# A change to a kernel

A Trainium2 kernel in raw Bass. Each change is traced through the code before it is run; then its result is given, and at the end why.

## The inputs

From the reference program:

~~~python
kernel_name = 'mk_adj_preln_d2_adj_r2_700eb2'
~~~

The reference program's inputs, by name, type and shape:

~~~text
x: float32 [6144, 128]
adj: float32 [6144, 6144]
L0_gnn_u: float32 [6144, 2]
L0_gnn_W1: float32 [128, 128]
L0_gnn_b1: float32 [128]
L0_gnn_W2: float32 [128, 128]
L0_gnn_b2: float32 [128]
L0_gnn_Wg: float32 [256, 128]
L0_gnn_bg: float32 [128]
L0_gnn_Wn: float32 [128, 2]
L0_gnn_bn: float32 [2]
L0_gnn_g_in: float32 [128]
L0_gnn_b_in: float32 [128]
L0_gnn_g_out: float32 [128]
L0_gnn_b_out: float32 [128]
L1_gnn_W: float32 [128, 128]
L1_gnn_b: float32 [128]
L1_gnn_a_s: float32 [128, 1]
L1_gnn_a_r: float32 [128, 1]
~~~

## The kernel

This version passes the check below. Parts that the changes do not touch are left out, as marked.

~~~python
from contextlib import ExitStack
# ... lines 2 to 8 stand in the diff
AX = mybir.AxisListType
P = 128
# ... lines 11 to 17 stand in the diff
class Steps:
    def __init__(self, sem, names):
        self.sem, self.names = sem, list(names)
        assert len(set(self.names)) == len(self.names)
    def at(self, n, name):
        return n * len(self.names) + self.names.index(name) + 1
    def all(self, rounds):
        return rounds * len(self.names)
# ... lines 26 to 29 left out
def per_tile(stat, width):
    return stat.unsqueeze(2).broadcast_to([stat.shape[0], stat.shape[1], width])
def per_column(row, tiles):
    return row.unsqueeze(1).broadcast_to([row.shape[0], tiles, row.shape[1]])
def build(nc, x, adj, u, W1, b1, W2, b2, Wg, bg, Wn, bn, g_in, b_in, g_out, b_out, W, b, a_s, a_r, out):
    N, D = x.shape
    NT = N // P
    GT = 4
    NG = NT // GT
    CW = 1024
    NC = N // CW
    SLOTS0 = 3
    UB = 2
    UC = CW // P // UB
    UG = NC * UC
    PW = GT * P
    PTL = CW // P
    NP = NT // PTL
    HALF = N // 2
    SLOTS1 = 4
    VB = 6
    VU = NT // VB
    NQ = NT // 2
    NI = NT // SLOTS1
    assert D == P and NC % SLOTS0 == 0 and UG % 2 == 0 and NP == NC and VU == 8 and NC * CW == N
    with ExitStack() as ctx:
        def sb(name, shape, dt=F32):
# ... lines 57 to 64 stand in the diff
        r_col = sb("r_col", [P, GT])
        gate = sb("gate", [P, NT])
        ident = sb("ident", [P, P])
        wcat = sb("wcat", [P, 2, 2 * P])
        wn_sb = sb("wn_sb", [P, 2])
        wT = sb("wT", [P, P])
        wraw = sb("wraw", [P, P])
        bcat = sb("bcat", [P, 2 * P])
        rows = sb("rows", [P, 7, P])
        ROW = {n: rows[:, i, :] for i, n in enumerate(("b2", "g_in", "b_in", "g_out", "b_out", "b", "a_s"))}
        ar_row = sb("ar_row", [P, P])
        bn_row = sb("bn_row", [P, 2])
        noise = sb("noise", [P, NT, 2])
        lstat = sb("lstat", [P, 10, PTL])
# ... lines 79 to 111 stand in the diff
        oT = sb("oT", [P, 2 * P])
        x1_in = sb("x1_in", [P, 2, P])
        fin = sb("fin", [P, 2, P])
        psum = ctx.enter_context(nc.psum_tensor("psum", [P, 8 * BANK], F32))
        def bank(i, n=1):
            return psum[:, i * BANK:(i + n) * BANK]
        turning0 = [bank(0, 2), bank(2, 2)]
        acc0 = bank(4)
        ep = [bank(5), bank(6), bank(7)]
        turning1 = [bank(0, 3), bank(3, 3)]
        acc1 = [bank(6)[:, 0:2 * P], bank(7)[:, 0:2 * P]]
        final = [bank(6)[:, 2 * P:4 * P], bank(7)[:, 2 * P:4 * P]]
        carry = nc.dram_tensor("carry", (N, 3 * P), F32, kind="Internal").ap()
        x_mid = nc.dram_tensor("x_mid", (N, D), F32, kind="Internal").ap()
        def by_tile(a):
            return a.rearrange("(t p) d -> p t d", p=P)
        consts_in = sem("consts_in")
# ... lines 129 to 146 stand in the diff
            *(f"gpre{t}" for t in range(GT)), *(f"view2_{t}" for t in range(GT)),
            "gap", "one_plus", "sigmoid", "mixed", "fused", "resid",
            *ln_vector_steps("out"), "normed", "scaled", "shifted", "x_mid",
            *ln_vector_steps("next"), "h1", "H", "Hs", "s", "Hr", "r", "r_wide"])
        epi_act = Steps(sem("epi_act"), ["exp", *ln_scalar_steps("out"), *ln_scalar_steps("next"), "h1T", "r_row"])
        epi_pe = Steps(sem("epi_pe"), ["mix01", "mix23", "turn", "H", "r_row"])
        carry_loaded = sem("carry_loaded")
        x_mid_stored = sem("x_mid_stored")
# ... lines 155 to 168 stand in the diff
        waits_met = sem("waits_met")
        def met(engine):
            engine.sem_inc(waits_met, 1)
        def at_slot(i, s):
            return i + s // SLOTS1, s % SLOTS1
        block = ctx.enter_context(nc.Block())
        @block.sync
        def _(sp):
            def load_piece(n):
                if n >= 2:
                    sp.wait_ge(piece_vec.sem, piece_vec.at(n - 2, "center_x"))
                sp.dma_start(tiles(x8[n % 2], PTL), by_tile(x)[:, n * PTL:(n + 1) * PTL, :]).then_inc(x_loaded[n % 2], 16)
            def store_carry(n):
                sp.wait_ge(piece_vec.sem, piece_vec.at(n, "mix3"))
                sp.dma_start(by_tile(carry)[:, n * PTL:(n + 1) * PTL, :], carry8).then_inc(carry_stored, 16)
# ... lines 184 to 222 left out
            sp.wait_ge(carry_stored, 16 * NP)
# ... lines 224 to 230 left out
            adj_tiles = adj.rearrange("(t p) c -> t p c", p=P)
            def load_half(k, s, c):
                sp.dma_start(slot[s][:, c * HALF:(c + 1) * HALF],
                             adj_tiles[k, :, c * HALF:(c + 1) * HALF]).then_inc(half_full[s][c], 16)
            for s in range(SLOTS1):
                if s == 0:
# ... lines 237 to 246 stand in the diff
                for q in range(2):
                    for c in range(2):
                        sp.wait_ge(probs_turned, (2 * i + q - 2) * VU + (c + 1) * (VU // 2))
                        for s in (2 * q, 2 * q + 1):
                            load_half(SLOTS1 * i + s, s, c)
        @block.gpsimd
        def _(pool):
# ... lines 254 to 257 left out
            pool.wait_ge(x_mid_stored, 16 * NG)
# ... lines 259 to 267 left out
        def _(act):
            def ln_scalar(steps, vec, n, tag, src, dst, stat):
                act.wait_ge(vec.sem, vec.at(n, f"center_{tag}"))
                act.activation(dst, src, ACT.Square).then_inc(steps.sem, 1)
                act.wait_ge(vec.sem, vec.at(n, f"power_{tag}"))
                act.activation(stat[3], stat[2], ACT.Ln, scale=1.0 / D, bias=eps[:, 0:1]).then_inc(steps.sem, 1)
                act.wait_ge(steps.sem, steps.at(n, f"log_{tag}"))
                act.activation(stat[4], stat[3], ACT.Exp, scale=-0.5).then_inc(steps.sem, 1)
            act.preload_act_table_set(TABLES)
            act.wait_ge(noise_vec.sem, noise_vec.at(0, "clipped"))
            act.activation(noise[:], noise[:], ACT.Ln).then_inc(noise_act.sem, 1)
            act.wait_ge(noise_act.sem, noise_act.at(0, "log"))
            act.activation(noise[:], noise[:], ACT.Ln, scale=-1.0, bias=eps[:, 1:2]).then_inc(noise_act.sem, 1)
# ... lines 281 to 289 stand in the diff
                        act.activation(xnT8[:, i * BANK:(i + 1) * BANK], ep[i], ACT.Copy).then_inc(piece_act.sem, 1)
                def exps():
                    act.wait_ge(piece_vec.sem, piece_vec.at(n, "zsub"))
                    act.activation(zbuf[:, 1], zbuf[:, 0], ACT.Exp).then_inc(piece_act.sem, 1)
                return [norms_x, norms_h, copies, exps]
            def evacuate(g, v, first):
                n = g * UG + v
# ... lines 297 to 303 stand in the diff
            estat = [lstat[:, i, 0:GT] for i in range(10)]
            def epi_exp(g):
                act.wait_ge(epi_vec.sem, epi_vec.at(g, f"view2_{GT - 1}"))
                act.activation(fg, fg, ACT.Exp, scale=-1.0).then_inc(epi_act.sem, 1)
            def epi_turn(g):
                act.wait_ge(epi_pe.sem, epi_pe.at(g, "turn"))
                act.activation(h1T, ep[2], ACT.Copy).then_inc(epi_act.sem, 1)
            def epi_r(g):
# ... lines 312 to 335 stand in the diff
                        f()
            copy_acc(NG - 1)
# ... lines 338 to 350 stand in the diff
                n = (2 * i + s // 2) * VU + v
# ... lines 352 to 376 stand in the diff
            pe.wait_ge(consts_in, 16 * 16)
            pe.transpose(ep[2][:, P:2 * P], wraw[:], ident[:]).then_inc(wT_turned, 1)
            def piece_turn(n):
                pe.wait_ge(piece_vec.sem, piece_vec.at(n, "xn"))
                for i in range(2):
                    if n >= 1:
                        pe.wait_ge(piece_vec.sem, piece_vec.at(n - 1, f"mix{2 + i}"))
                    for t in range(4):
                        mm = pe.transpose(ep[i][:, t * P:(t + 1) * P], tiles(xn8, PTL)[:, 4 * i + t, :], ident[:])
                    mm.then_inc(piece_pe.sem, 1)
            def piece_logits(n):
                if n == 0:
                    pe.wait_ge(wT_ready, 1)
                pe.wait_ge(piece_act.sem, piece_act.at(n, "xnT1"))
                for t in range(PTL):
                    mm = pe.matmul(ep[2][:, 2 * t:2 * t + 2], xnT8[:, t * P:(t + 1) * P], wn_sb[:], start=True, stop=True)
                mm.then_inc(piece_pe.sem, 1)
            def piece_mix(n):
                for i in range(4):
                    if i >= 2:
                        pe.wait_ge(piece_vec.sem, piece_vec.at(n, f"mix{i - 2}"))
                    for t in range(2):
                        mm = pe.matmul(ep[i % 2][:, t * 2 * P:(t + 1) * 2 * P], xnT8[:, (2 * i + t) * P:(2 * i + t + 1) * P],
                                       wcat[:, 0, :], start=True, stop=True)
                    mm.then_inc(piece_pe.sem, 1)
            def turn(g, v, first):
                n = g * UG + v
                c, w = v // UC, v % UC
                s = c % SLOTS0
# ... lines 406 to 412 stand in the diff
                                          ring[s][:, t, (w * UB + j) * P:(w * UB + j + 1) * P], ident[:])
# ... lines 414 to 427 stand in the diff
                    pe.wait_ge(acc_copied, g + 1)
                    pe.wait_ge(piece_vec.sem, piece_vec.all(NP))
                for t in range(2):
                    mm = pe.matmul(ep[i][:, t * 2 * P:(t + 1) * 2 * P], rawT[:, (2 * i + t) * P:(2 * i + t + 1) * P],
                                   wcat[:, 1, :], start=True, stop=True)
                mm.then_inc(epi_pe.sem, 1)
            def epi_turn(g):
                pe.wait_ge(epi_vec.sem, epi_vec.at(g, "h1"))
                for t in range(GT):
                    mm = pe.transpose(ep[2][:, t * P:(t + 1) * P], h1[:, t * P:(t + 1) * P], ident[:])
                mm.then_inc(epi_pe.sem, 1)
            def epi_h(g):
                pe.wait_ge(epi_act.sem, epi_act.at(g, "h1T"))
                for t in range(GT):
                    mm = pe.matmul(ep[0][:, t * P:(t + 1) * P], h1T[:, t * P:(t + 1) * P], wT[:], start=True, stop=True)
                mm.then_inc(epi_pe.sem, 1)
            def epi_r(g):
                pe.wait_ge(epi_vec.sem, epi_vec.at(g, "r_wide"))
                for t in range(GT):
                    mm = pe.matmul(ep[1][:, t * P:(t + 1) * P], dlt[:, t * P:(t + 1) * P], ident[:], start=True, stop=True)
                mm.then_inc(epi_pe.sem, 1)
            def epilogue(g):
                return {0: [lambda: epi_mix(g, 0), lambda: epi_mix(g, 1)], 14: [lambda: epi_turn(g)],
                        16: [lambda: epi_h(g)], 20: [lambda: epi_r(g)]}
            piece_turn(0)
# ... lines 453 to 464 stand in the diff
                    turn(g, v, False)
                    if v == 0:
                        gather(g - 1, UG - 1, False)
                    else:
                        gather(g, v - 1, False)
                    for f in todo.get(v - 1, []):
# ... lines 471 to 475 left out
            def turn1(q, qs, v, first):
# ... lines 477 to 479 left out
                if not (first and v < 2):
                    pe.wait_ge(probT_ready[v % 2], q * (VU // 2) + v // 2)
                for j in range(VB):
                    for t in range(2):
                        mm = pe.transpose(turning1[v % 2][:, (2 * j + t) * P:(2 * j + t + 1) * P],
                                          slot[2 * qs + t][:, (v * VB + j) * P:(v * VB + j + 1) * P], ident[:])
                mm.then_inc(probs_turned, 1)
            def gather1(q, qs, v):
                pe.wait_ge(probT_ready[v % 2], q * (VU // 2) + v // 2 + 1)
                for j in range(VB):
                    blk = v * VB + j
                    mm = pe.matmul(acc1[qs], feats[:, blk, :], probT[v % 2][:, j * 2 * P:(j + 1) * 2 * P],
# ... lines 492 to 498 stand in the diff
            def pair(q, qs, first):
                for v in range(VU):
                    turn1(q, qs, v, first)
                    if v == 0 and not first:
                        gather1(q - 1, 1 - qs, VU - 1)
                    if v >= 1:
# ... lines 505 to 507 left out
            pe.wait_ge(epi_vec.sem, epi_vec.all(NG))
            pe.wait_ge(epi_act.sem, epi_act.all(NG))
# ... lines 510 to 517 left out
        def _(vec):
            def ln_vector(steps, acts, n, tag, src, center, sq_, stat, tl, ready=None):
                ssum, nmean, power, _, seed, var, s2, s2v, fix, rstd = stat
                def done(name):
                    vec.wait_ge(steps.sem, steps.at(n, name))
                vec.tensor_reduce(ssum, src, AX.X, ALU.add).then_inc(steps.sem, 1)
                done(f"sum_{tag}")
                vec.tensor_scalar(nmean, ssum, -1.0 / D, None, ALU.mult).then_inc(steps.sem, 1)
                done(f"mean_{tag}")
                vec.tensor_tensor(tiles(center, tl), src, per_tile(nmean, D), ALU.add).then_inc(steps.sem, 1)
                vec.wait_ge(acts.sem, acts.at(n, f"square_{tag}"))
                vec.tensor_reduce(power, tiles(sq_, tl), AX.X, ALU.add).then_inc(steps.sem, 1)
                done(f"power_{tag}")
                vec.tensor_scalar(var, power, 1.0 / D, LN_EPS, ALU.mult, ALU.add).then_inc(steps.sem, 1)
                vec.wait_ge(acts.sem, acts.at(n, f"seed_{tag}"))
                vec.tensor_tensor(s2, seed, seed, ALU.mult).then_inc(steps.sem, 1)
                done(f"seed2_{tag}")
                vec.tensor_tensor(s2v, s2, var, ALU.mult).then_inc(steps.sem, 1)
                done(f"seed2var_{tag}")
                vec.tensor_scalar(fix, s2v, -0.5, 1.5, ALU.mult, ALU.add).then_inc(steps.sem, 1)
# ... lines 538 to 566 stand in the diff
                if n == 0:
# ... lines 568 to 573 stand in the diff
                vec.tensor_tensor(z, ep[2][:, 0:2 * PTL].rearrange("p (t k) -> p t k", k=2),
                                  noise[:, n * PTL:(n + 1) * PTL, :], ALU.add).then_inc(ps.sem, 1)
                done("z")
                vec.tensor_tensor(zmax, z[:, :, 0], z[:, :, 1], ALU.max).then_inc(ps.sem, 1)
                done("zmax")
                vec.tensor_tensor(z, z, per_tile(zmax, 2), ALU.subtract).then_inc(ps.sem, 1)
                vec.wait_ge(piece_act.sem, piece_act.at(n, "exp"))
                vec.tensor_tensor(esum, e[:, :, 0], e[:, :, 1], ALU.add).then_inc(ps.sem, 1)
                done("esum")
                vec.reciprocal(erec, esum).then_inc(ps.sem, 1)
                done("erec")
                vec.tensor_tensor(p1, e[:, :, 1], erec, ALU.mult).then_inc(ps.sem, 1)
                vec.tensor_tensor(hard, z[:, :, 1], z[:, :, 0], ALU.is_gt).then_inc(ps.sem, 1)
                done("hard")
                vec.tensor_tensor(ysum, hard, p1, ALU.add).then_inc(ps.sem, 1)
# ... lines 589 to 605 stand in the diff
            def epi_view2(g):
                es = epi_vec
                vec.wait_ge(carry_loaded, 32 * (g + 1))
                for t in range(GT):
                    if t % 2 == 0:
                        vec.wait_ge(epi_pe.sem, epi_pe.at(g, ("mix01", "mix23")[t // 2]))
                    ps = ep[t // 2][:, (t % 2) * 2 * P:(t % 2) * 2 * P + P]
                    vec.scalar_tensor_tensor(tiles(fg)[:, t, :], ps, gate[:, bass.ds(g * GT + t, 1)],
                                             carry_in[:, t, 0:P], ALU.mult, ALU.add).then_inc(es.sem, 1)
                for t in range(GT):
                    ps = ep[t // 2][:, (t % 2) * 2 * P + P:(t % 2 + 1) * 2 * P]
                    vec.scalar_tensor_tensor(tiles(v2)[:, t, :], ps, gate[:, bass.ds(g * GT + t, 1)],
                                             ROW["b2"], ALU.mult, ALU.add).then_inc(es.sem, 1)
            def epi_fuse(g):
                es = epi_vec
                def done(name):
                    vec.wait_ge(es.sem, es.at(g, name))
# ... lines 623 to 630 left out
            def epi_resid(g):
                es = epi_vec
                def done(name):
                    vec.wait_ge(es.sem, es.at(g, name))
# ... lines 635 to 641 left out
            def epi_x_mid(g):
                es = epi_vec
                def done(name):
                    vec.wait_ge(es.sem, es.at(g, name))
                vec.tensor_tensor(tiles(y), tiles(dlt), per_tile(estat[9], D), ALU.mult).then_inc(es.sem, 1)
                done("normed")
                vec.tensor_tensor(tiles(y), tiles(y), per_column(ROW["g_out"], GT), ALU.mult).then_inc(es.sem, 1)
                done("scaled")
                vec.tensor_tensor(tiles(y), tiles(y), per_column(ROW["b_out"], GT), ALU.add).then_inc(es.sem, 1)
                done("shifted")
                vec.tensor_tensor(y, y, x_in, ALU.add).then_inc(es.sem, 1)
                done("x_mid")
            def epi_norm_next(g):
                es = epi_vec
                ln_vector(es, epi_act, g, "next", tiles(y), dlt, sq, estat, GT)
                vec.scalar_tensor_tensor(tiles(h1), tiles(dlt), 0.0, per_tile(estat[9], D),
                                         ALU.max, ALU.mult).then_inc(es.sem, 1)
            def epi_heads(g):
                es = epi_vec
# ... lines 661 to 666 stand in the diff
                vec.tensor_tensor(tiles(fg), H, per_column(ROW["a_s"], GT), ALU.mult).then_inc(es.sem, 1)
                done("Hs")
                vec.tensor_reduce(s_col[:, bass.ts(g, GT)], tiles(fg), AX.X, ALU.add).then_inc(es.sem, 1)
                vec.tensor_tensor(tiles(v2), H, per_column(ar_row[:], GT), ALU.mult).then_inc(es.sem, 1)
                done("Hr")
# ... lines 672 to 686 stand in the diff
            epi_fuse(NG - 1)
            epi_resid(NG - 1)
            epi_norm_out(NG - 1)
            epi_x_mid(NG - 1)
            epi_norm_next(NG - 1)
            epi_heads(NG - 1)
            def score(i, s, c, first):
# ... lines 694 to 717 stand in the diff
                vec.tensor_reduce(rinv[:], sums[:, 2 * qs:2 * qs + 2, :], AX.X, ALU.add).then_inc(fv.sem, 1)
                vec.wait_ge(fv.sem, fv.at(q, "total"))
                vec.reciprocal(rinv[:], rinv[:]).then_inc(fv.sem, 1)
                vec.wait_ge(fv.sem, fv.at(q, "rinv"))
                vec.wait_ge(fin_turned, q + 1)
                vec.wait_ge(xm_loaded, 16 * (q + 1))
                vec.tensor_tensor(fin[:], tiles(final[qs], 2), per_tile(rinv[:], P), ALU.mult).then_inc(fv.sem, 1)
                vec.wait_ge(fv.sem, fv.at(q, "scaled"))
                vec.tensor_tensor(fin[:], fin[:], x1_in[:], ALU.add).then_inc(fv.sem, 1)
            def step(i, s, first):
# ... lines 728 to 749 stand in the diff
        'L1_gnn_W', 'L1_gnn_b', 'L1_gnn_a_s', 'L1_gnn_a_r']
def kernel(**inputs):
    import numpy as _np
    import concourse.bacc as _bacc
    from concourse import mybir as _mybir
# ... lines 755 to 765 left out
~~~

## The check

Each version is built for the chip and then run in the instruction-level simulator with its race detector on. The run must end, and the outputs must be finite and agree with the reference within bounds. A version can fail by a data race, a semaphore race, a deadlock, NaN or inf, wrong values, a read of memory that it has not written, or a refusal by the build. The simulator fills memory that was never written with NaN and refuses most reads of bytes that still belong to an earlier tile.

## Change 1, to the kernel above

~~~diff
--- before.py
+++ after.py
@@ -2,7 +2,7 @@
 import concourse.bass as bass
 from concourse import mybir
 F32 = mybir.dt.float32
-BF16 = mybir.dt.bfloat16
+F32R = mybir.dt.float32r
 U8 = mybir.dt.uint8
 ALU = mybir.AluOpType
 ACT = mybir.ActivationFunctionType
@@ -11,7 +11,8 @@
 BANK = 512
 U_FLOOR = 1e-10
 LN_EPS = 1e-5
-NEG = -9000000000000000.0
+UNIT = 2.0 ** -53
+STEEP = -3.0e38
 LOWEST = -3.0e38
 SLOPE = 0.2
 TABLES = "natural_log_exp_and_others"
@@ -57,8 +58,6 @@
             return ctx.enter_context(nc.sbuf_tensor(name, shape, dt))
         def sem(name):
             return ctx.enter_context(nc.semaphore(name))
-        stage = sb("stage", [P, SLOTS1 * N])
-        work = sb("work", [P, 11264])
         feats = sb("feats", [P, NT, D])
         r_row = sb("r_row", [P, N])
         s_col = sb("s_col", [P, NT])
@@ -79,33 +78,35 @@
         zbuf = sb("zbuf", [P, 2, PTL, 2])
         zstat = sb("zstat", [P, 6, PTL])
         eps = sb("eps", [P, 2])
-        ring = [stage[:, s * GT * CW:(s + 1) * GT * CW].rearrange("p (t c) -> p t c", t=GT) for s in range(SLOTS0)]
-        xg0 = SLOTS0 * GT * CW
-        gated = stage[:, xg0:xg0 + NT * D].rearrange("p (t d) -> p t d", t=NT)
-        e0 = xg0 + NT * D
-        carry_in = stage[:, e0:e0 + GT * 3 * P].rearrange("p (t d) -> p t d", t=GT)
-        e0 += GT * 3 * P
-        def epi(i):
-            return stage[:, e0 + i * PW:e0 + (i + 1) * PW]
+        ones = sb("ones", [P, 1])
         def tiles(a, n=GT):
             return a.rearrange("p (t d) -> p t d", t=n)
-        x_in, rawT, fg, v2, dlt, y, sq, h1, h1T = (epi(i) for i in range(9))
-        assert e0 + 9 * PW <= SLOTS1 * N
-        turned = [work[:, i * UB * PW:(i + 1) * UB * PW] for i in range(2)]
-        w0 = 2 * UB * PW
-        PX = PTL * D
-        def piece(i, n=1):
-            return work[:, w0 + i * PX:w0 + (i + n) * PX]
-        x8 = [piece(0), piece(1)]
-        c8, sq8, xn8, xnT8 = piece(2), piece(3), piece(4), piece(5)
-        carry8 = piece(6, 3).rearrange("p (t d) -> p t d", t=PTL)
-        assert w0 + 9 * PX <= 11264
+        with ExitStack() as l0:
+            def sb0(name, shape, dt=F32):
+                return l0.enter_context(nc.sbuf_tensor(name, shape, dt))
+            ring_mem = sb0("ring_mem", [P, SLOTS0 * GT * CW])
+            ring = [ring_mem[:, s * GT * CW:(s + 1) * GT * CW].rearrange("p (t c) -> p t c", t=GT)
+                    for s in range(SLOTS0)]
+            gated_hi = sb0("gated_hi", [P, NT, D], F32R)
+            gated_lo = sb0("gated_lo", [P, NT, D], F32R)
+            turned_hi = [sb0(f"turned_hi{i}", [P, UB * PW], F32R) for i in range(2)]
+            turned_lo = [sb0(f"turned_lo{i}", [P, UB * PW], F32R) for i in range(2)]
+            PX = PTL * D
+            scratch = sb0("scratch", [P, 7 * PX])
+        x8 = [scratch[:, i * PX:(i + 1) * PX] for i in range(2)]
+        xn8, sq8 = (scratch[:, i * PX:(i + 1) * PX] for i in (2, 3))
+        xnT8 = sq8
+        carry8 = tiles(scratch[:, 4 * PX:7 * PX], PTL)
+        carry_in = tiles(scratch[:, 0:GT * 3 * P])
+        e0 = GT * 3 * P
+        x_in, rawT, fg, v2, dlt, y, sq, h1, h1T = (scratch[:, e0 + i * PW:e0 + (i + 1) * PW] for i in range(9))
+        assert e0 + 9 * PW <= 7 * PX
+        stage = sb("stage", [P, SLOTS1 * N])
         slot = [stage[:, s * N:(s + 1) * N] for s in range(SLOTS1)]
-        mbias = [work[:, i * HALF // 2:(i + 1) * HALF // 2].bitcast(BF16) for i in range(2)]
-        p0 = HALF
-        probT = [work[:, p0 + i * VB * 2 * P:p0 + (i + 1) * VB * 2 * P] for i in range(2)]
-        assert p0 + 4 * VB * P <= 11264
+        probT = [sb(f"probT{i}", [P, VB * 2 * P]) for i in range(2)]
+        mask = [sb(f"mask{i}", [P, HALF], U8) for i in range(2)]
         maxes = sb("maxes", [P, 2])
+        top = sb("top", [P, 1])
         negmax = sb("negmax", [P, SLOTS1])
         sums = sb("sums", [P, SLOTS1, 2])
         rinv = sb("rinv", [P, 2])
@@ -129,18 +130,20 @@
         noise_in = sem("noise_in")
         x_loaded = [sem("x_loaded0"), sem("x_loaded1")]
         ident_ready = sem("ident_ready")
-        noise_vec = Steps(sem("noise_vec"), ["eps_log", "eps_ln", "clipped", "bias"])
+        noise_vec = Steps(sem("noise_vec"), ["eps_log", "eps_ln", "one", "clipped", "bias"])
         noise_act = Steps(sem("noise_act"), ["log", "loglog"])
+        attend_ready = sem("attend_ready")
         wT_turned, wT_ready = sem("wT_turned"), sem("wT_ready")
         piece_vec = Steps(sem("piece_vec"), [
             *ln_vector_steps("x"), "h", *ln_vector_steps("h"), "normed", "scaled", "xn",
-            "z", "zmax", "zsub", "esum", "erec", "p1", "hard", "y", "gate", "gated", "mix0", "mix1", "mix2", "mix3"])
+            "z", "zmax", "zsub", "esum", "erec", "p1", "hard", "y", "gate", "gated", "hi", "lo", "mix0", "mix1", "mix2", "mix3"])
         piece_act = Steps(sem("piece_act"), [*ln_scalar_steps("x"), *ln_scalar_steps("h"), "xnT0", "xnT1", "exp"])
         piece_pe = Steps(sem("piece_pe"), ["turn0", "turn1", "logits", "mix0", "mix1", "mix2", "mix3"])
         carry_stored = sem("carry_stored")
         chunk_full = [sem(f"chunk_full{s}") for s in range(SLOTS0)]
         blocks_turned = sem("blocks_turned")
-        turned_ready = [sem("turned_ready0"), sem("turned_ready1")]
+        lo_ready = [sem("lo_ready0"), sem("lo_ready1")]
+        hi_ready = [sem("hi_ready0"), sem("hi_ready1")]
         unit_summed = sem("unit_summed")
         acc_copied = sem("acc_copied")
         epi_vec = Steps(sem("epi_vec"), [
@@ -155,14 +158,15 @@
         half_full = [[sem(f"half_full{s}_{c}") for c in range(2)] for s in range(SLOTS1)]
         leaky_ready = sem("leaky_ready")
         mask_ready = sem("mask_ready")
+        sums_copied = sem("sums_copied")
         product_ready = sem("product_ready")
         half_max = sem("half_max")
-        max_ready = sem("max_ready")
+        top_ready, max_ready = sem("top_ready"), sem("max_ready")
         exp_done = sem("exp_done")
         probs_turned = sem("probs_turned")
         probT_ready = [sem("probT_ready0"), sem("probT_ready1")]
         probs_summed = sem("probs_summed")
-        fin_vec = Steps(sem("fin_vec"), ["oT", "total", "rinv", "scaled", "out"])
+        fin_vec = Steps(sem("fin_vec"), ["total", "rinv", "scaled", "out"])
         fin_turned = sem("fin_turned")
         xm_loaded = sem("xm_loaded")
         out_stored = sem("out_stored")
@@ -237,10 +241,6 @@
                     sp.wait_ge(blocks_turned, NG * UG)
                 if s == 2:
                     sp.wait_ge(unit_summed, NG * UG)
-                    sp.wait_ge(epi_vec.sem, epi_vec.all(NG))
-                    sp.wait_ge(epi_act.sem, epi_act.all(NG))
-                    sp.wait_ge(epi_pe.sem, epi_pe.all(NG))
-                    sp.wait_ge(x_mid_stored, 16 * NG)
                 for c in range(2):
                     load_half(s, s, c)
             with sp.Fori(1, NI) as i:
@@ -281,9 +281,9 @@
             def piece_steps(n):
                 st = [lstat[:, i, :] for i in range(10)]
                 def norms_x():
-                    ln_scalar(piece_act, piece_vec, n, "x", c8, sq8, st)
+                    ln_scalar(piece_act, piece_vec, n, "x", xn8, sq8, st)
                 def norms_h():
-                    ln_scalar(piece_act, piece_vec, n, "h", c8, sq8, st)
+                    ln_scalar(piece_act, piece_vec, n, "h", xn8, sq8, st)
                 def copies():
                     for i in range(2):
                         act.wait_ge(piece_pe.sem, piece_pe.at(n, f"turn{i}"))
@@ -297,7 +297,7 @@
                 act.wait_ge(blocks_turned, n + 1)
                 if not (first and v < 2):
                     act.wait_ge(unit_summed, n - 1)
-                act.activation(turned[v % 2], turning0[v % 2], ACT.Copy).then_inc(turned_ready[v % 2], 1)
+                act.activation(turned_hi[v % 2][:], turning0[v % 2], ACT.Copy).then_inc(hi_ready[v % 2], 1)
             def copy_acc(g):
                 act.wait_ge(unit_summed, (g + 1) * UG)
                 act.activation(rawT, acc0, ACT.Copy).then_inc(acc_copied, 1)
@@ -312,24 +312,24 @@
                 act.wait_ge(epi_pe.sem, epi_pe.at(g, "r_row"))
                 act.activation(r_row[:, bass.ts(g, PW)], ep[1], ACT.Copy).then_inc(epi_act.sem, 1)
             def epilogue(g):
-                return {1: [lambda: epi_exp(g)],
-                        5: [lambda: ln_scalar(epi_act, epi_vec, g, "out", dlt, sq, estat)],
-                        11: [lambda: ln_scalar(epi_act, epi_vec, g, "next", dlt, sq, estat)],
+                return {3: [lambda: epi_exp(g)],
+                        6: [lambda: ln_scalar(epi_act, epi_vec, g, "out", dlt, sq, estat)],
+                        12: [lambda: ln_scalar(epi_act, epi_vec, g, "next", dlt, sq, estat)],
                         15: [lambda: epi_turn(g)],
                         21: [lambda: epi_r(g)]}
             for f in piece_steps(0):
                 f()
             for c in range(NC):
-                nxt = piece_steps(c + 1) if c + 1 < NP else []
+                norms_x, norms_h, copies, exps_z = piece_steps(min(c + 1, NP - 1))
+                between = [[norms_x], [norms_h], [copies, exps_z], []] if c + 1 < NP else [[]] * UC
                 for w in range(UC):
-                    if w < len(nxt):
-                        nxt[w]()
                     evacuate(0, c * UC + w, True)
+                    for f in between[w]:
+                        f()
             with act.Fori(1, NG) as g:
                 todo = epilogue(g - 1)
                 for v in range(UG):
-                    if v % 2 == 0:
-                        evacuate(g, v, False)
+                    evacuate(g, v, False)
                     if v == 0:
                         copy_acc(g - 1)
                     for f in todo.get(v, []):
@@ -338,13 +338,20 @@
             for fs in epilogue(NG - 1).values():
                 for f in fs:
                     f()
+            def masks(i, s, c, first=False):
+                i, s = at_slot(i, s)
+                act.wait_ge(half_full[s][c], 16 * (i + 1))
+                if not first:
+                    act.wait_ge(half_max, 2 * (SLOTS1 * i + s) + c - 1)
+                act.activation(mask[c][:], slot[s][:, c * HALF:(c + 1) * HALF], ACT.Relu,
+                               scale=STEEP, bias=ones[:]).then_inc(mask_ready, 1)
             def exps(i, s, c, first):
                 i, s = at_slot(i, s)
                 act.wait_ge(max_ready, SLOTS1 * i + s + 1)
                 if c == 0 and not first:
                     act.wait_ge(fin_vec.sem, fin_vec.at(2 * i + s // 2 - 2, "total"))
                 half = slot[s][:, c * HALF:(c + 1) * HALF]
-                act.activation(half, half, ACT.Exp, bias=negmax[:, s:s + 1],
+                act.activation(half, half, ACT.Exp, bias=negmax[:, s:s + 1], scale=1.0 / UNIT,
                                accum_out=sums[:, s, c:c + 1]).then_inc(exp_done, 1)
             def evacuate1(i, s, v, first):
                 i, s = at_slot(i, s)
@@ -352,25 +359,42 @@
                 act.wait_ge(probs_turned, n + 1)
                 if not (first and v < 2):
                     act.wait_ge(probs_summed, n - 1)
-                act.activation(probT[v % 2], turning1[v % 2], ACT.Copy).then_inc(probT_ready[v % 2], 1)
-            def step(i, s, start=False, fresh=False):
+                act.activation(probT[v % 2][:], turning1[v % 2], ACT.Copy).then_inc(probT_ready[v % 2], 1)
+            def copy_sums(q, qs):
+                act.wait_ge(probs_summed, VU * (q + 1))
+                if not (isinstance(q, int) and q == 0):
+                    act.wait_ge(fin_turned, q)
+                act.activation(oT[:], acc1[qs], ACT.Copy).then_inc(sums_copied, 1)
+            def step(i, s, start=False, fresh=False, last=False, here=True):
                 quarter = VU // 2 * (s % 2)
                 for c in range(2):
                     if not (start and s == 0):
                         exps(i, s - 1, c, start or fresh)
+                    if c == 0 and here:
+                        masks(i, s, 1, start and s == 0)
+                    if c == 1 and not last:
+                        masks(i, s + 1, 0, False)
                     if not (start and s < 2):
                         for v in (quarter + 2 * c, quarter + 2 * c + 1):
                             evacuate1(i, s - 2, v, start and s == 2)
-            for s in range(1, SLOTS1):
+                            if v == 1 and not start:
+                                j, t = at_slot(i, s - 4)
+                                copy_sums(2 * j + t // 2, t // 2)
+            act.wait_ge(unit_summed, NG * UG)
+            act.wait_ge(epi_vec.sem, epi_vec.all(NG))
+            act.wait_ge(epi_pe.sem, epi_pe.all(NG))
+            masks(0, 0, 0, True)
+            for s in range(SLOTS1):
                 step(0, s, start=True)
             step(1, 0, fresh=True)
             with act.Fori(1, NI - 1) as i:
                 for s in range(1, SLOTS1 + 1):
                     step(*at_slot(i, s))
             for s in range(1, SLOTS1 + 1):
-                step(NI - 1, s) if s < SLOTS1 else step(NI, 0)
+                step(NI - 1, s, last=s >= SLOTS1 - 1, here=s < SLOTS1)
             for v in range(VU // 2, VU):
                 evacuate1(NI - 1, 2, v, False)
+            copy_sums(NQ - 1, 1)
         @block.tensor
         def _(pe):
             pe.wait_ge(ident_ready, 2)
@@ -406,7 +430,7 @@
                 if w == 0:
                     pe.wait_ge(chunk_full[s], 16 * (g * (NC // SLOTS0) + c // SLOTS0 + 1))
                 if not (first and v < 2):
-                    pe.wait_ge(turned_ready[v % 2], g * (UG // 2) + v // 2)
+                    pe.wait_ge(lo_ready[v % 2], g * (UG // 2) + v // 2)
                 for j in range(UB):
                     for t in range(GT):
                         mm = pe.transpose(turning0[v % 2][:, j * PW + t * P:j * PW + (t + 1) * P],
@@ -414,14 +438,19 @@
                 mm.then_inc(blocks_turned, 1)
             def gather(g, v, first):
                 if first and v % UC == 0:
-                    pe.wait_ge(piece_vec.sem, piece_vec.at(v // UC, "gated"))
+                    pe.wait_ge(piece_vec.sem, piece_vec.at(v // UC, "lo"))
                 if v == 0 and not first:
                     pe.wait_ge(acc_copied, g)
-                pe.wait_ge(turned_ready[v % 2], g * (UG // 2) + v // 2 + 1)
+                pe.wait_ge(hi_ready[v % 2], g * (UG // 2) + v // 2 + 1)
                 for j in range(UB):
                     blk = v * UB + j
-                    mm = pe.matmul(acc0, gated[:, blk, :], turned[v % 2][:, j * PW:(j + 1) * PW],
-                                   start=blk == 0, stop=blk == NT - 1)
+                    cols = slice(j * PW, (j + 1) * PW)
+                    pe.matmul(acc0, gated_hi[:, blk, :], turned_hi[v % 2][:, cols], start=blk == 0, stop=False)
+                    pe.matmul(acc0, gated_lo[:, blk, :], turned_hi[v % 2][:, cols], start=False, stop=False)
+                    if j == 0:
+                        pe.wait_ge(lo_ready[v % 2], g * (UG // 2) + v // 2 + 1)
+                    mm = pe.matmul(acc0, gated_hi[:, blk, :], turned_lo[v % 2][:, cols], start=False,
+                                   stop=blk == NT - 1)
                 mm.then_inc(unit_summed, 1)
             def epi_mix(g, i):
                 if i == 0:
@@ -453,12 +482,12 @@
             piece_logits(0)
             piece_mix(0)
             for v in range(UG):
-                c, w = v // UC, v % UC
                 turn(0, v, True)
                 if v >= 1:
                     gather(0, v - 1, True)
-                if c + 1 < NP and w < 3:
-                    (piece_turn, piece_logits, piece_mix)[w](c + 1)
+                if v // UC + 1 < NP:
+                    for f in {2: (piece_turn, piece_logits), 3: (piece_mix,)}.get(v % UC, ()):
+                        f(v // UC + 1)
             with pe.Fori(1, NG) as g:
                 todo = epilogue(g - 1)
                 for v in range(UG):
@@ -492,7 +521,7 @@
                                    start=blk == 0, stop=blk == NT - 1)
                 mm.then_inc(probs_summed, 1)
             def turn_sums(q, qs):
-                pe.wait_ge(fin_vec.sem, fin_vec.at(q, "oT"))
+                pe.wait_ge(sums_copied, q + 1)
                 for t in range(2):
                     mm = pe.transpose(final[qs][:, t * P:(t + 1) * P], oT[:, t * P:(t + 1) * P], ident[:])
                 mm.then_inc(fin_turned, 1)
@@ -538,29 +567,37 @@
                 done(f"fix_{tag}")
                 vec.tensor_tensor(rstd, seed, fix, ALU.mult).then_inc(steps.sem, 1)
                 done(f"rstd_{tag}")
+            vec.wait_ge(consts_in, 16 * 16)
+            vec.tensor_scalar(ROW["a_s"], ROW["a_s"], UNIT, None, ALU.mult).then_inc(attend_ready, 1)
+            vec.tensor_scalar(ar_row[:], ar_row[:], UNIT, None, ALU.mult).then_inc(attend_ready, 1)
             vec.memset(eps[:, 0:1], LN_EPS).then_inc(noise_vec.sem, 1)
             vec.memset(eps[:, 1:2], U_FLOOR).then_inc(noise_vec.sem, 1)
+            vec.memset(ones[:], 1.0).then_inc(noise_vec.sem, 1)
             vec.wait_ge(noise_in, 32)
             vec.tensor_scalar(noise[:], noise[:], U_FLOOR, 1.0, ALU.max, ALU.min).then_inc(noise_vec.sem, 1)
             vec.wait_ge(noise_act.sem, noise_act.at(0, "loglog"))
             vec.tensor_tensor(noise[:], per_column(bn_row[:], NT), noise[:], ALU.subtract).then_inc(noise_vec.sem, 1)
-            def do_piece(n):
-                ps = piece_vec
-                st = [lstat[:, i, :] for i in range(10)]
+            ps = piece_vec
+            pstat = [lstat[:, i, :] for i in range(10)]
+            def piece_done(n):
                 def done(name):
                     vec.wait_ge(ps.sem, ps.at(n, name))
+                return done
+            def piece_h(n):
+                st = pstat
                 vec.wait_ge(x_loaded[n % 2], 16 * (n // 2 + 1))
-                ln_vector(ps, piece_act, n, "x", tiles(x8[n % 2], PTL), c8, sq8, st, PTL)
+                ln_vector(ps, piece_act, n, "x", tiles(x8[n % 2], PTL), xn8, sq8, st, PTL)
                 if n >= 1:
                     vec.wait_ge(carry_stored, 16 * n)
                 h8 = carry8[:, :, 2 * P:3 * P]
-                vec.scalar_tensor_tensor(h8, tiles(c8, PTL), 0.0, per_tile(st[9], D), ALU.max, ALU.mult).then_inc(ps.sem, 1)
+                vec.scalar_tensor_tensor(h8, tiles(xn8, PTL), 0.0, per_tile(st[9], D), ALU.max, ALU.mult).then_inc(ps.sem, 1)
+            def piece_xn(n):
+                st, done = pstat, piece_done(n)
+                h8 = carry8[:, :, 2 * P:3 * P]
                 done("h")
-                ln_vector(ps, piece_act, n, "h", h8, c8, sq8, st, PTL)
-                vec.tensor_tensor(tiles(xn8, PTL), tiles(c8, PTL), per_tile(st[9], D), ALU.mult).then_inc(ps.sem, 1)
+                ln_vector(ps, piece_act, n, "h", h8, xn8, sq8, st, PTL)
+                vec.tensor_tensor(tiles(xn8, PTL), tiles(xn8, PTL), per_tile(st[9], D), ALU.mult).then_inc(ps.sem, 1)
                 done("normed")
-                if n == 0:
-                    vec.wait_ge(consts_in, 16 * 16)
                 vec.tensor_tensor(tiles(xn8, PTL), tiles(xn8, PTL), per_column(ROW["g_in"], PTL), ALU.mult).then_inc(ps.sem, 1)
                 done("scaled")
                 vec.tensor_tensor(tiles(xn8, PTL), tiles(xn8, PTL), per_column(ROW["b_in"], PTL), ALU.add).then_inc(ps.sem, 1)
@@ -568,6 +605,8 @@
                     vec.wait_ge(wT_turned, 1)
                     vec.tensor_copy(wT[:], ep[2][:, P:2 * P]).then_inc(wT_ready, 1)
                     vec.wait_ge(noise_vec.sem, noise_vec.at(0, "bias"))
+            def piece_gate(n):
+                done = piece_done(n)
                 z, e = zbuf[:, 0], zbuf[:, 1]
                 zmax, esum, erec, p1, hard, ysum = (zstat[:, i, :] for i in range(6))
                 vec.wait_ge(piece_pe.sem, piece_pe.at(n, "logits"))
@@ -589,17 +628,24 @@
                 done("y")
                 vec.tensor_tensor(gate[:, n * PTL:(n + 1) * PTL], ysum, p1, ALU.subtract).then_inc(ps.sem, 1)
                 done("gate")
-                vec.tensor_tensor(gated[:, n * PTL:(n + 1) * PTL, :], tiles(xn8, PTL),
-                                  per_tile(gate[:, n * PTL:(n + 1) * PTL], D), ALU.mult).then_inc(ps.sem, 1)
+                here = slice(n * PTL, (n + 1) * PTL)
+                vec.wait_ge(piece_pe.sem, piece_pe.at(n, "turn1"))
+                vec.tensor_tensor(tiles(xn8, PTL), tiles(xn8, PTL), per_tile(gate[:, here], D), ALU.mult).then_inc(ps.sem, 1)
+                done("gated")
+                vec.tensor_copy(gated_hi[:, here, :], tiles(xn8, PTL)).then_inc(ps.sem, 1)
+                done("hi")
+                vec.tensor_tensor(gated_lo[:, here, :], tiles(xn8, PTL), gated_hi[:, here, :].bitcast(F32),
+                                  ALU.subtract).then_inc(ps.sem, 1)
+            def piece_mix(n):
                 for i in range(4):
                     vec.wait_ge(piece_pe.sem, piece_pe.at(n, f"mix{i}"))
                     vec.tensor_tensor(carry8[:, 2 * i:2 * i + 2, 0:2 * P], tiles(ep[i % 2], 2),
                                       per_column(bcat[:], 2), ALU.add).then_inc(ps.sem, 1)
-            def evacuate(g, v):
-                n = g * UG + v
-                vec.wait_ge(blocks_turned, n + 1)
-                vec.wait_ge(unit_summed, n - 1)
-                vec.tensor_copy(turned[v % 2], turning0[v % 2]).then_inc(turned_ready[v % 2], 1)
+            piece_parts = [piece_h, piece_xn, piece_gate, piece_mix]
+            def evacuate(g, v, first):
+                vec.wait_ge(hi_ready[v % 2], g * (UG // 2) + v // 2 + 1)
+                vec.tensor_tensor(turned_lo[v % 2][:], turning0[v % 2], turned_hi[v % 2][:].bitcast(F32),
+                                  ALU.subtract).then_inc(lo_ready[v % 2], 1)
             estat = [lstat[:, i, 0:GT] for i in range(10)]
             v1 = carry_in[:, :, P:2 * P]
             hres = carry_in[:, :, 2 * P:3 * P]
@@ -661,6 +707,7 @@
                 def done(name):
                     vec.wait_ge(es.sem, es.at(g, name))
                 H = feats[:, bass.ts(g, GT), :]
+                vec.wait_ge(attend_ready, 2)
                 vec.wait_ge(epi_pe.sem, epi_pe.at(g, "H"))
                 vec.tensor_tensor(H, tiles(ep[0]), per_column(ROW["b"], GT), ALU.add).then_inc(es.sem, 1)
                 done("H")
@@ -672,15 +719,19 @@
                 vec.tensor_reduce(r_col[:], tiles(v2), AX.X, ALU.add).then_inc(es.sem, 1)
                 done("r")
                 vec.tensor_copy(tiles(dlt), per_tile(r_col[:], P)).then_inc(es.sem, 1)
-            for n in range(NP):
-                do_piece(n)
+            for part in piece_parts:
+                part(0)
+            for c in range(NC):
+                for w in range(UC):
+                    evacuate(0, c * UC + w, True)
+                    if c + 1 < NP:
+                        piece_parts[w](c + 1)
             with vec.Fori(1, NG) as g:
                 h = g - 1
                 todo = {2: [epi_view2], 4: [epi_fuse], 6: [epi_resid, epi_norm_out], 10: [epi_x_mid],
                         12: [epi_norm_next], 18: [epi_heads]}
                 for v in range(UG):
-                    if v % 2 == 1:
-                        evacuate(g, v)
+                    evacuate(g, v, False)
                     for f in todo.get(v, ()):
                         f(h)
             epi_view2(NG - 1)
@@ -694,24 +745,20 @@
                 half = slot[s][:, c * HALF:(c + 1) * HALF]
                 n = 2 * (SLOTS1 * i + s) + c
                 vec.wait_ge(half_full[s][c], 16 * (i + 1))
-                if not first:
-                    vec.wait_ge(half_max, n - 1)
-                vec.tensor_scalar(mbias[c], half, 0.0, NEG, ALU.is_le, ALU.mult).then_inc(mask_ready, 1)
+                vec.wait_ge(mask_ready, n + 1)
                 vec.scalar_tensor_tensor(half, r_row[:, c * HALF:(c + 1) * HALF], s_col[:, bass.ds(SLOTS1 * i + s, 1)],
                                          half, ALU.add, ALU.mult).then_inc(product_ready, 1)
-                vec.wait_ge(mask_ready, n + 1)
                 vec.wait_ge(product_ready, n + 1)
                 vec.scalar_tensor_tensor(half, half, SLOPE, half, ALU.mult, ALU.max).then_inc(leaky_ready, 1)
                 vec.wait_ge(leaky_ready, n + 1)
                 met(vec)
-                vec.tensor_tensor_reduce(half, half, mbias[c], 1.0, LOWEST, ALU.add, ALU.max,
+                vec.tensor_tensor_reduce(half, half, mask[c][:], 1.0, LOWEST, ALU.subtract, ALU.max,
                                          maxes[:, c:c + 1]).then_inc(half_max, 1)
             def row_max(i, s):
                 vec.wait_ge(half_max, 2 * (SLOTS1 * i + s) + 2)
-                vec.tensor_reduce(negmax[:, s:s + 1], maxes[:], AX.X, ALU.max, negate=True).then_inc(max_ready, 1)
-            def copy_sums(q, qs):
-                vec.wait_ge(probs_summed, VU * (q + 1))
-                vec.tensor_copy(oT[:], acc1[qs]).then_inc(fin_vec.sem, 1)
+                vec.tensor_reduce(top[:], maxes[:], AX.X, ALU.max).then_inc(top_ready, 1)
+                vec.wait_ge(top_ready, SLOTS1 * i + s + 1)
+                vec.tensor_scalar(negmax[:, s:s + 1], top[:], -1.0 / UNIT, None, ALU.mult).then_inc(max_ready, 1)
             def finish(q, qs):
                 fv = fin_vec
                 vec.wait_ge(exp_done, 4 * (q + 1))
@@ -728,22 +775,18 @@
                 q = 2 * i + s // 2 - 2
                 ends = s % 2 == 0 and not first
                 score(i, s, 0, first and s == 0)
-                if ends:
-                    copy_sums(q, s // 2)
                 score(i, s, 1, first and s == 0)
                 if ends:
                     finish(q, s // 2)
                 row_max(i, s)
             vec.wait_ge(epi_act.sem, epi_act.at(NG - 1, "r_row"))
             vec.wait_ge(epi_vec.sem, epi_vec.all(NG))
-            vec.wait_ge(unit_summed, NG * UG)
             for s in range(SLOTS1):
                 step(0, s, True)
             with vec.Fori(1, NI) as i:
                 for s in range(SLOTS1):
                     step(i, s, False)
             for q in (NQ - 2, NQ - 1):
-                copy_sums(q, q % 2)
                 finish(q, q % 2)
 _INS = ['x', 'adj', 'L0_gnn_u', 'L0_gnn_W1', 'L0_gnn_b1', 'L0_gnn_W2', 'L0_gnn_b2', 'L0_gnn_Wg', 'L0_gnn_bg',
         'L0_gnn_Wn', 'L0_gnn_bn', 'L0_gnn_g_in', 'L0_gnn_b_in', 'L0_gnn_g_out', 'L0_gnn_b_out',
~~~

### Trace

1. Hunks, in order.
- Constants: BF16 becomes F32R; NEG becomes UNIT = 2^-53 and STEEP.
- Memory: `stage` and `work` go. An inner scope `l0` holds ring_mem, gated_hi/lo, turned_hi/lo and scratch. After it come stage, probT, U8 masks and `top`; `ones` is new.
- Semaphores: noise_vec gains "one"; piece_vec gains "hi" and "lo"; lo_ready/hi_ready, attend_ready, sums_copied and top_ready are new; fin_vec loses "oT".
- sync: four epilogue waits before slot 2 go.
- Scalar: evacuates every unit, runs masks and copy_sums, and pieces are reordered.
- Tensor: three F32R matmuls per block; pieces move to v%4 = 2 and 3.
- Vector: a_s and ar_row are scaled; pieces are split in four; evacuate is a subtract; score uses masks; row_max has two steps.

2. Numbers. VU = 8 and VB = 6 give NT = 48, N = 6144, NG = 12, UG = 24, UC = 4, NP = NC = 6, HALF = 3072, NI = 12, NQ = 24. Names before `l0` come to about 59.3 KB per partition. `l0` holds 49152 + 2·24576 + 8192 + 8192 + 28672 = 143360, total near 202.7 KB. The Trainium skill's SBUF page gives about 208 KiB = 212992 usable, so there is about 10 KB spare. The second set (98304 + 12288 + 6144 + about 3.2 KB) is smaller.

3. Which old bytes does the second set cover, if it starts where `l0` started? Slots 0 and 1 are exactly ring_mem, slot 2 gated_hi, slot 3 gated_lo. probT and mask0 lie on turned_hi/lo. mask1 runs over turned_lo1 and the first 2048 bytes of scratch; maxes through fin end near scratch byte 5300, inside carry_in (6144 bytes). y and x_in are not reached.
- Slots 0, 1: `sp.wait_ge(blocks_turned, NG * UG)` covers every ring read. Slots 2, 3: `unit_summed` covers every gated read. The removed epilogue waits guarded memory that no longer lies there.
- probT and masks: Scalar waits for unit_summed, epi_vec.all and epi_pe.all first.
- maxes, top: Vector waits for epi_vec.all. x1_in: pool waits for x_mid_stored, which follows the last carry_in read.

4. Does the epilogue collide with pieces inside scratch? carry_in and x_in lie on x8; rawT and fg on xn8; v2 and dlt on sq8; y, sq, h1, h1T on carry8. `sp.wait_ge(carry_stored, 16 * NP)` precedes the left-out lines that presumably load carry_in, and view2 waits for carry_loaded. rawT is first written after unit_summed 24; gather(0,20) waited for piece 5's "lo", the last xn8 read. Ordered on the printed lines, with the loads themselves unseen.

5. `xnT8 = sq8`: can Square of piece n+1 overwrite xnT8 while Tensor's mix n reads it? Square waits for center_x(n+1); Vector issues that after piece_mix(n), which waits for mix3. Within a piece, the copies follow "turn", which follows "xn", hence power_h.
xn8 is now the centre as well. The in-place gate multiply waits for `piece_pe.at(n, "turn1")`, so the transposes have read it; Square reads finish before the seed wait. The next center_x follows done("sum_x"), whose count lies past "lo".

6. Hi/lo handshake. Scalar's unit n waits for unit_summed ≥ n-1, so gather n-2 is complete; that gather waited for lo n-2, which had read turned_hi. Vector's lo n waits for hi n, which covers turned_lo reuse too. turn(v) waits for lo_ready ≥ g·12 + v//2, so both readers of turning0 are finished, and Scalar and Vector never read the banks together. At g=0, v=2 this is lo_ready[0] ≥ 1, from unit 0.

7. Deadlock in the first phase, c=0. Tensor: turn0; turn1, gather0; turn2, gather1, piece_turn(1), logits; turn3, gather2, mix. Vector: lo0, h; lo1, xn; lo2, gate; lo3, mix. Scalar: hi0, norms_x; hi1, norms_h; hi2, copies, exp; hi3. piece_turn(1) needs xn, issued before lo2; gather2 needs lo2, issued before gate; mix i≥2 needs Vector's mix0 after lo3, which needs turn3 and gather1. No cycle. gather(0,4) at v=5 finds piece 1 finished.

8. The Fori of layer 0. mix on Tensor at v=1, view2 at 2, exp at 3, fuse at 4, out norm at 6 on both, next norm at 12 on both, h1 turn at 15 on Tensor and Scalar, H at 17, heads at 18, r at 21. Each engine evacuates v before blocking, and each producer stands at an earlier or equal v. Tensor at 21 needs only lo20 and r_wide.

9. F32R operands: both sides of each matmul are F32R tiles written by instructions with F32R output; Vector reads them back by bitcast. acc0 is 512 fp32, one bank. hi·hi + lo·hi + hi·lo drops only lo·lo. The flags are start once at blk 0 and stop last.

10. Scores. a_s and ar_row carry 2^-53 and attend_ready ≥ 2 precedes their use. Mask Relu(-3e38·adj + 1) gives 1 at zero and 0 at a positive entry; subtracting 1 equals -2^53 in old units, near -9e15. negmax is -top·2^53 and exp scales by 2^53, so a fully masked row still gives uniform weights. `ones` is set before "clipped", which Scalar awaited. A negative adj entry could break this; the inputs' values are not printed.

11. Masks order: (0,0), (0,1), (1,0), … equals n, so mask_ready ≥ n+1 matches. Buffer reuse waits for half_max ≥ n-1. Product waits for the mask, so raw adj is read before the in-place write. At step(i,3), masks(i+1,0,0) needs probs_turned half-way through pair (i,0), evacuated in step 2. At step (i+1,1), masks(·,2,0) needs pair (i,1) half turned, evacuated at step (i+1,0). No cycle.

12. copy_sums: step(1,0) gives at_slot(1,-4) = (0,0), q=0. step(11,4) gives q=22, and the tail gives 23. It runs after evacuating v=1 of pair q+1, which needs gather(q,7). oT reuse waits for fin_turned q. The place of turn_sums in `pair` is left out; at v=0 it would deadlock against evacuation of v=1. The printed `if v >= 1:` just before the omitted lines leaves a later place open. Vector's finish comes before row_max(s), which Scalar needs only at the next step. The bank of acc1[qs] is next written after max_ready, hence after final is read.

13. The earlier consts_in wait on Vector would hang only if some constants load were queued behind center_x; those loads are left out.

14. Forecast: no printed line gives a fault. The riskiest new access is Scalar's write of xnT8 over sq8 and back, closed by Vector's wait for `mix3` ahead of center_x. The residual risk lies in the left-out load order and turn_sums place. A pass is expected.

Verdict before the run: it passes the check (chance of passing: 77 in 100).

### Result

The version passed the check.

## Why change 1 passed

A near version deadlocked:

~~~text
DeadlockException: Deadlock detected!
simulate(): machine quiescent with 19 timeline(s) still parked — deadlock:
  Core 0: ACT waits for DVE, DVE waits for ACT.
  The program has branches, so an instruction said to be still to come may never run.
  Core 0: ACT is stuck at I-524 (Activation, kernel.py:307): epi_vec (Sem124) is 0 and must be >= 8. DVE I-3492 (TensorScalarPtr, kernel.py:659) would add 1, but comes 4 instructions after I-3481, where DVE is stuck; 85 more instructions would add to it.
  Core 0: DVE is stu
~~~

From that version to this one:

~~~diff
--- before.py
+++ after.py
@@ -313,7 +313,7 @@
                 act.activation(r_row[:, bass.ts(g, PW)], ep[1], ACT.Copy).then_inc(epi_act.sem, 1)
             def epilogue(g):
-                return {1: [lambda: epi_exp(g)],
-                        5: [lambda: ln_scalar(epi_act, epi_vec, g, "out", dlt, sq, estat)],
-                        11: [lambda: ln_scalar(epi_act, epi_vec, g, "next", dlt, sq, estat)],
+                return {3: [lambda: epi_exp(g)],
+                        6: [lambda: ln_scalar(epi_act, epi_vec, g, "out", dlt, sq, estat)],
+                        12: [lambda: ln_scalar(epi_act, epi_vec, g, "next", dlt, sq, estat)],
                         15: [lambda: epi_turn(g)],
                         21: [lambda: epi_r(g)]}
~~~

The place easiest to break is the layer-0 loop, where the epilogue of one group runs inside the next. The change makes every unit need both engines: Scalar's `evacuate` increments `hi_ready`, and Vector's `evacuate` waits for it and increments `lo_ready`. Vector therefore cannot start `epi_view2`, entry 2 of its `todo`, until Scalar has evacuated unit 2.

The near version put `epi_exp` at Scalar's v=1. There Scalar waits for `view2_3`, the eighth `epi_vec` step, so for `at(0, ...)` the value is 8; the message prints exactly "is 0 and must be >= 8". Vector stands 4 instructions ahead of an `epi_vec` increment, likely in `evacuate(g, 2)` on `hi_ready`, since the message is cut off there. Scalar would issue that increment only at v=2.

The line `return {3: [lambda: epi_exp(g)],` puts the wait after units 2 and 3 are evacuated. Entries 5 and 11 had the same form against Vector's 6 and 12 (not run separately); 6 and 12 fit because Scalar calls `evacuate(g, v, False)` before its `todo`.

In the earlier kernel 1, 5 and 11 were safe: `if v % 2 == 0` on Scalar and `if v % 2 == 1` on Vector split the units, so Vector evacuated nothing at v=2, 6 or 12. The rule comes from the code and the message.

On a chip. No chip run of this version is shown, and a pass in the simulator leaves that open.

The trace in hindsight. The forecast was right. Step 8 decided it: "each engine evacuates v before blocking, and each producer stands at an earlier or equal v" is the condition the near version broke, with its waits at 1, 5 and 11 against producers at 2, 6 and 12. Step 14 nevertheless named the `xnT8` overlay as the riskiest access rather than this schedule. 

Steps 4, 12 and 13 rested on left-out lines: the `carry_in` loads, the place of `turn_sums` in `pair`, and the order of the constants' loads. The pass settles that none of them fails under the check. Step 10's doubt about a negative `adj` entry is settled only for the inputs that were run.

To carry over. When work that two engines shared by alternate units becomes a chain through both for every unit, recheck each epilogue wait in the loop: its producer must sit at an iteration that needs no hand-off which the waiting engine issues only after that wait.
